# A change to a kernel

A Trainium2 kernel in raw Bass. Each change is traced through the code before it is run; then its result is given, and at the end why.

## The inputs

From the reference program:

~~~python
kernel_name = 'mk_prb_d1_jaxref_r4_7df91a'
_drawn_inputs = setup_inputs
def setup_inputs(seed: int=0):
    np.random.seed(seed)
    _w = jnp.asarray
    def _L0_attn_setup():
        import math
        import jax, jax.numpy as jnp
        import numpy as np
        IN_F, OUT_F, HID = (1024, 1024, 1024)
        WINDOW, STRIPES = (6, 3)
        def make_sparse_mask(n_in=IN_F, n_out=OUT_F, window=WINDOW, stripes=STRIPES):
            m = np.zeros((n_in, n_out), dtype=np.float32)
            stride = int(math.sqrt(n_in))
            for k in range(stripes):
                ps = stride * k
                for i in range(0, n_in, window):
                    m[ps + i:ps + i + window, i:i + window] = 1.0
            mb = m.astype(bool)
            return jnp.asarray((mb | mb.T).astype(np.float32))
        key = jax.random.key(seed)
        k1, k2, k3, k4 = jax.random.split(key, 4)
        scale = 1.0 / math.sqrt(IN_F)
        x = jax.random.normal(k1, (8, 192, IN_F), dtype=jnp.float32)
        w1 = jax.random.normal(k2, (HID, IN_F), dtype=jnp.float32) * scale
        w2 = jax.random.normal(k3, (OUT_F, HID), dtype=jnp.float32) * scale
        b2 = jax.random.normal(k4, (OUT_F,), dtype=jnp.float32) * scale
        return {'x': x, 'w1': w1, 'w2': w2, 'b2': b2, 'sparse_mask': make_sparse_mask()}
    _L0_attn_in = _L0_attn_setup()
    def _L0_ffn_setup():
        import jax, jax.numpy as jnp
        import numpy as np
        E4M3_MAX = 448.0
        E5M2_MAX = 57344.0
        EPS = 1e-12
        IN_FEATURES = 1024
        OUT_FEATURES = 1024
        BATCH, SEQ = (1, 512)
        def _amax_to_scale(amax, fp8_max):
            return fp8_max / jnp.maximum(amax, EPS)
        def _to_fp8_saturated(t, fp8_max, fp8_dtype):
            return jnp.clip(t, -fp8_max, fp8_max).astype(fp8_dtype)
        key = jax.random.key(seed)
        kx, kw, kb = jax.random.split(key, 3)
        x = jax.random.normal(kx, (BATCH, SEQ, IN_FEATURES), dtype=jnp.float32)
        weight = jax.random.normal(kw, (OUT_FEATURES, IN_FEATURES), dtype=jnp.float32) * 0.02
        bias = jax.random.normal(kb, (OUT_FEATURES,), dtype=jnp.float32) * 0.02
        return {'x': x, 'weight': weight, 'bias': bias}
    _L0_ffn_in = _L0_ffn_setup()
    _d = {'L0_attn_x': _L0_attn_in['x'], 'L0_attn_w1': _L0_attn_in['w1'], 'L0_attn_w2': _L0_attn_in['w2'], 'L0_attn_b2': _L0_attn_in['b2'], 'L0_attn_sparse_mask': _L0_attn_in['sparse_mask'], 'L0_ffn_weight': _L0_ffn_in['weight'], 'L0_ffn_bias': _L0_ffn_in['bias']}
    _x0 = _d['L0_attn_x']
    _d['L0_attn_x'] = jax.random.normal(jax.random.fold_in(jax.random.key(seed), 1), (8, 512, 1024), dtype=_x0.dtype)
    del _x0
    return _d
def setup_inputs(seed=0):
    import zlib
    import numpy as np
    out = dict(_drawn_inputs(seed))
    spreads = {}
    factors = {'L0_attn_b2': 4.58, 'L0_ffn_bias': 3.428}
    for name, (base, spread) in spreads.items():
        noise = np.random.default_rng([zlib.crc32(name.encode()), seed]).standard_normal(out[name].shape)
        drawn = base * np.exp(spread * noise) if base else spread * noise
        out[name] = jnp.asarray(drawn.astype(out[name].dtype))
    for name, factor in factors.items():
        out[name] = (out[name] * factor).astype(out[name].dtype)
    return out
~~~

## The kernel

This version passes the check below. Parts that the changes do not touch are left out, as marked.

~~~python
from contextlib import ExitStack
import concourse.bass as bass
from concourse import mybir
ALU = mybir.AluOpType
ACT = mybir.ActivationFunctionType
AX_X = mybir.AxisListType.X
F32 = mybir.dt.float32
F16 = mybir.dt.float16
E5M2 = mybir.dt.float8e5
U32 = mybir.dt.uint32
I32 = mybir.dt.int32
RMAX = bass.bass_isa.ReduceOp.max
RADD = bass.bass_isa.ReduceOp.add
P = 128
D = 1024
KB = D // P
HALF = 512
WINDOW, STRIPES = 6, 3
REACH = 32 * (STRIPES - 1) + WINDOW - 1
C0 = [max(0, P * b - REACH) for b in range(KB)]
C1 = [min(D, P * b + P + REACH) for b in range(KB)]
OFF = [sum(C1[a] - C0[a] for a in range(b)) for b in range(KB + 1)]
BAND = OFF[KB]
LN_EPS = 1e-5
AMAX_EPS = 1e-12
E4M3_MAX, E5M2_MAX = 448.0, 57344.0
XSCALE = 1024.0
ASCALE = 32768.0
A_TINY = 1e-20
E4M3_LOW = 2.0 ** -6
ROUND4 = 1.5 * 2.0 ** 20
EXP_BITS = 0x7F800000
A_AT = 4
KEEP_WARM = 3
WQ_COPY_AT = (14, 15, 16, 17, 18, 19, 20, 21)
SG = 4
FOLD_AT = 5
ACT_SUMS = ((0, 1, 2), (0, 1))
def sparse_linear_plus_fp8_linear(
    nc: bass.Bass,
    x: bass.AP,
# ... lines 42 to 48 left out
):
    x_rows = x.rearrange("b s d -> (b s) d").rearrange("(n p) d -> n p d", p=P)
    out_rows = out.rearrange("b s d -> (b s) d").rearrange("(n p) d -> n p d", p=P)
    NT = x_rows.shape[0]
    NG = NT // SG
# ... lines 54 to 56 left out
    mask_rows = mask.rearrange("(n p) d -> n p d", p=P)
    mask_pieces = mask.rearrange("r (h t) -> (r h) t", h=2).rearrange("(n p) t -> n p t", p=P)
    NM = mask_pieces.shape[0]
    assert NM == NT // 2 and NT % SG == 0
    with ExitStack() as ctx:
        def sb(name, shape, dt):
            return ctx.enter_context(nc.sbuf_tensor(name, shape, dt))
        def psum(name, shape, dt):
            return ctx.enter_context(nc.psum_tensor(name, shape, dt))
        def sem(name):
            return ctx.enter_context(nc.semaphore(name))
        x_all = sb("x_all", [P, NT, D], F32)
        w2_nat = x_all[:, 0:KB, :]
        w_raw = x_all[:, KB:2 * KB, :]
        w1_sb = x_all[:, 2 * KB:4 * KB:2, :]
        w2T = x_all[:, 2 * KB + 1:4 * KB:2, :]
# ... lines 73 to 76 left out
        def high_bytes(t, i):
            return t[:, i, :].bitcast(E5M2).rearrange("p (d two) -> p d two", two=2)[:, :, 1]
# ... lines 79 to 81 left out
        t1 = sb("t1", [P, 2, D], F32)
        band = t1[:, :, :].rearrange("p a d -> p (a d)")[:, 0:BAND]
        sq = [xs[:, 1, :], hl[:, 1, :].bitcast(F32)] \
            + [t[:, :, :].rearrange("p a d -> p (a d)").bitcast(F32) for t in (xqT, xq)]
        mask_piece = sb("mask_piece", [P, HALF], F32)
        junk = [mask_piece[:, 0:HALF // 2].bitcast(E5M2), mask_piece[:, HALF // 2:HALF].bitcast(E5M2)]
        fold = sb("fold", [P, 2, HALF], F32)
        Ah = sb("Ah", [P, BAND], F16)
        Al = sb("Al", [P, BAND], F16)
        wqT = sb("wqT", [P, KB, D], F16)
        b2_bc = sb("b2_bc", [P, D], F32)
        bias_bc = sb("bias_bc", [P, D], F32)
        wq_nat = [hlT[:, i, h * D:h * D + D] for i in range(2) for h in range(2)] \
            + [t[:, h * HALF:h * HALF + HALF].bitcast(F16) for t in (b2_bc, bias_bc) for h in range(2)]
        identF = sb("identF", [P, P], F32)
        identH = sb("identH", [P, P], F16)
        minus_half = sb("minus_half", [P, SG], F32)
        plus_half = sb("plus_half", [P, 1], F32)
        minus_d = sb("minus_d", [P, 2], F32)
        neg_mean = sb("neg_mean", [P, NT], F32)
# ... lines 102 to 105 left out
        maxsq = sb("maxsq", [P, NT], F32)
# ... lines 107 to 115 left out
        psT = psum("psT", [P, D], F32)
        psY = psum("psY", [P, D], F32)
        psF = psum("psF", [P, D], F32)
        psZ = psum("psZ", [P, D], F32)
        psW = psT[:, 0:HALF].bitcast(F16)
        psA = [ps[:, at:at + C1[b] - C0[b]] for b, (ps, at) in enumerate(
            [(psY, 0), (psY, HALF), (psF, 0), (psF, HALF), (psZ, 0), (psZ, HALF), (psT, HALF),
             (psY, C1[0] - C0[0])])]
# ... lines 124 to 130 left out
        band_loaded = sem("band_loaded")
        biases_loaded = sem("biases_loaded")
        x_loaded = [sem(f"x_loaded{j}") for j in range(SG)]
# ... lines 134 to 139 left out
        w_summed = sem("w_summed")
        w_rounded = sem("w_rounded")
        wq_transposed = sem("wq_transposed")
        wq_copied_a = sem("wq_copied_a")
        wq_copied_v = sem("wq_copied_v")
        w2_transposed = sem("w2_transposed")
        w2_copied_a = sem("w2_copied_a")
        w2_copied_v = sem("w2_copied_v")
        a_step = sem("a_step")
        a_masked = sem("a_masked")
        band_counted = sem("band_counted")
# ... lines 151 to 155 left out
        mean_a = sem("mean_a")
# ... lines 157 to 160 left out
        squared = sem("squared")
        row_max = sem("row_max")
# ... lines 163 to 218 left out
        def when_mask_leaves_band(eng):
            eng.wait_ge(flag_ready, 1)
            return eng.If(eng.value_load(flag[0:1, 0:1], min_val=0, max_val=1))
        def over_tiles(eng, period):
            period(0, 0, 0)
            period(1, 0, 1)
            with eng.Fori(1, NT // 2 - 1) as m:
                for j in range(2):
                    period(2 * m + j, m, j)
            period(NT - 2, NT // 2 - 1, 0)
            period(NT - 1, NT // 2 - 1, 1)
        def first(q):
            return isinstance(q, int) and q < 2
        def worked_out(eng, *values):
            for value in values:
                if not isinstance(value, int):
                    eng.to_reg(value)
        def last(q):
            return isinstance(q, int) and q == NT - 1
        @block.sync
        def _(sp):
# ... lines 240 to 243 left out
            def load_x(g, j):
                if not isinstance(g, int) or g > 0:
                    sp.wait_ge(x_loaded[j], 16 * g)
                sp.dma_start(x_all[:, SG * g + j, :], x_rows[SG * g + j]).then_inc(x_loaded[j], 16)
            for i in range(KB):
                sp.wait_ge(w2_transposed, i + 1)
                load_x(i // SG, i % SG)
            def load_behind_weight(i):
                sp.wait_ge(w_rounded, i + 1)
                load_x((KB + i) // SG, i % SG)
            for j in range(KB):
                sp.dma_start(w1_sb[:, j, :], w1_rows[j]).then_inc(w1_loaded[j], 16)
                load_behind_weight(j)
            for b in range(KB):
                sp.dma_start(band[:, OFF[b]:OFF[b + 1]], mask_rows[b, :, C0[b]:C1[b]])\
                    .then_inc(band_loaded, 16)
            for i in range(2 * KB):
                if i % 2 == 0:
                    sp.wait_ge(a_step, i // 2 + 1)
                load_x((2 * KB + i) // SG, i % SG)
            sp.wait_ge(wq_transposed, KB)
            sp.dma_start(b2_bc[:, :], b2.partition_broadcast(P)).then_inc(biases_loaded, 16)
            sp.dma_start(bias_bc[:, :], bias.partition_broadcast(P)).then_inc(biases_loaded, 16)
            def transpose_parts(q, par):
                worked_out(sp, q - 1, q + 1)
                sp.wait_ge(wq_transposed, KB)
                sp.wait_ge(xl_ready, q + 1)
                if not first(q):
                    sp.wait_ge(y_done, q - 1)
                sp.dma_start(hlT[:, par, :].rearrange("p (k r) -> p k r", r=P), hl[:, par, :],
                             transpose=True).then_inc(hlT_loaded[par], 16)
            def transpose_quantised(q, par):
                worked_out(sp, q - 1, q + 1)
                sp.wait_ge(row_max, NT)
                sp.wait_ge(xq_ready, q + 1)
                if not first(q):
                    sp.wait_ge(f_done, q - 1)
                sp.dma_start(xqT[:, par, :].rearrange("p (k r) -> p k r", r=P), xq[:, par, :],
                             transpose=True).then_inc(xqT_loaded[par], 16)
            def load_mask(m):
                if isinstance(m, int) and m == 0:
                    sp.wait_ge(squared, NT)
                else:
                    sp.wait_ge(mask_counted, m)
                sp.dma_start(mask_piece[:, :], mask_pieces[m]).then_inc(mask_loaded, 16)
            def store(q):
                sp.wait_ge(out_ready, q + 1)
                sp.dma_start(out_rows[q], x_all[:, q, :]).then_inc(stored, 16)
            def period(q, m, par):
                if not (isinstance(q, int) and q >= NT - 2):
                    transpose_parts(q + 2, par)
                if not last(q):
                    transpose_quantised(q + 1, 1 - par)
                if not (isinstance(q, int) and q == 0):
                    store(q - 1)
                if par == 1 and not last(q):
                    load_mask(m + 1)
# ... lines 301 to 309 left out
            def turns(n, turn):
                turn(0)
                with sp.Fori(1, n) as i:
                    turn(i)
            def later(i, signal, value):
                if not isinstance(i, int):
                    sp.wait_ge(signal, value)
            def weights(j):
                later(j, g_w2_copied, j)
                sp.dma_start(w1_sb[:, j, :], w1_rows[j]).then_inc(g_loaded, 16)
                sp.dma_start(w2_slot, w2_rows[j]).then_inc(g_loaded, 16)
            def mask_block(b):
                later(b, g_attn_masked, b)
                sp.dma_start(mask_slot, mask_rows[b]).then_inc(g_mask_loaded, 16)
            def tile(t):
                later(t, g_stored, 16 * t)
                sp.dma_start(x_slot, x_rows[t]).then_inc(g_x_loaded, 16)
                sp.wait_ge(g_sum, 3 * t + 3)
                sp.dma_start(out_rows[t], sum_slot).then_inc(g_stored, 16)
# ... lines 329 to 334 left out
        def _(pool):
# ... lines 336 to 346 left out
            pool.wait_ge(w_rowmax, 1)
            nc.gpsimd.partition_all_reduce(w_am, w_pm, P, RMAX).then_inc(w_amax, 1)
            for j in range(KB):
                pool.wait_ge(expo_ready, j + 1)
# ... lines 351 to 354 left out
                nc.gpsimd.tensor_tensor(wq_nat[j], w_raw[:, j, :], expo[j % 2],
                                        ALU.subtract).then_inc(w_rounded, 1)
            def step(g):
                cols = bass.ds(SG * g, SG)
                pool.wait_ge(var_ready, g + 1)
                nc.gpsimd.tensor_tensor(rs[:, cols], var_s[:, cols], minus_half[:, :], ALU.pow)\
                    .then_inc(stat_step, 1)
                pool.wait_ge(stat_step, 2 * g + 1)
                nc.gpsimd.tensor_tensor(nb[:, cols], neg_mean[:, cols], rs[:, cols], ALU.mult)\
                    .then_inc(stat_step, 1)
            WIDTHS = [HALF >> n for n in range(HALF.bit_length())]
            def means(g):
                pairs = bass.ds(SG * g + 2, 2)
                done = (len(WIDTHS) + 1) * (g - FOLD_AT) + 1
                worked_out(pool, done, 16 * g + 16)
                pool.wait_ge(w_rounded, KB)
                pool.wait_ge(x_loaded[2], 16 * g + 16)
                pool.wait_ge(x_loaded[3], 16 * g + 16)
                pool.wait_ge(fold_step, done)
                nc.gpsimd.tensor_tensor(fold[:, :, :], x_all[:, pairs, 0:HALF], x_all[:, pairs, HALF:D],
                                        ALU.add).then_inc(fold_step, 1)
                for n, w in enumerate(WIDTHS[1:]):
                    pool.wait_ge(fold_step, done + n + 1)
                    nc.gpsimd.tensor_tensor(fold[:, :, 0:w], fold[:, :, 0:w], fold[:, :, w:2 * w], ALU.add)\
                        .then_inc(fold_step, 1)
                pool.wait_ge(fold_step, done + len(WIDTHS))
                nc.gpsimd.tensor_tensor(neg_mean[:, pairs], fold[:, :, 0], minus_d[:, :], ALU.mult)\
                    .then_inc(mean_p, 1)
                pool.wait_ge(mean_p, g - FOLD_AT + 1)
                pool.sem_inc(fold_step, 1)
            with pool.Fori(0, FOLD_AT - 2) as g:
# ... lines 386 to 389 left out
            pool.wait_ge(a_rowmax, 1)
            nc.gpsimd.partition_all_reduce(a_am, a_pm, P, RMAX).then_inc(a_amax, 1)
            means(NG - 1)
            with pool.Fori(NG - 3, NG - 1) as g:
                step(g)
            pool.wait_ge(row_max, NT - 1)
            nc.gpsimd.memset(xqT[:, 0, :], 0.0).then_inc(xqT_zeroed, 1)
            pool.wait_ge(x_rowmax, 1)
            nc.gpsimd.partition_all_reduce(x_sq, x_pm, P, RMAX).then_inc(x_sqmax, 1)
            pool.wait_ge(x_sqmax, 1)
            nc.gpsimd.tensor_tensor(x_am, x_sq, plus_half[:, :], ALU.pow).then_inc(x_amax, 1)
            step(NG - 1)
            def add_bias(q):
                worked_out(pool, q, q + 1)
                pool.wait_ge(biases_loaded, 32)
                pool.wait_ge(xs_ready, q + 1)
                nc.gpsimd.tensor_tensor(x_all[:, q, :], x_all[:, q, :], bias_bc[:, :], ALU.add)\
                    .then_inc(bias_added, 1)
            def period(q, m, par):
                if not last(q):
                    add_bias(q + 1)
                    worked_out(pool, q, q + 1)
                    pool.wait_ge(biases_loaded, 32)
                    pool.wait_ge(gelu_ready, q + 1)
                    pool.wait_ge(bias_added, q + 1)
                    nc.gpsimd.tensor_tensor(x_all[:, q, :], x_all[:, q, :], t1[:, par, :], ALU.add)\
                        .then_inc(u_ready, 1)
            add_bias(0)
            over_tiles(pool, period)
            pool.wait_ge(off_ready, 1)
            nc.gpsimd.partition_all_reduce(off_any, off_cnt, P, RADD).then_inc(off_reduced, 1)
        @block.scalar
        def _(act):
            act.preload_act_table(ACT.Gelu)
            def copy_w2(j):
                act.wait_ge(w2_transposed, j + 1)
                act.activation(w2T[:, :, P * j:P * j + P],
                               (psT, psZ)[j % 2][:, :].rearrange("p (k t) -> p k t", k=KB),
                               ACT.Copy).then_inc(w2_copied_a, 1)
            def scale_w(j):
                act.activation(w_raw[:, j, :], w_raw[:, j, :], ACT.Copy, scale=ws).then_inc(w_scaled, 1)
            def copy_wq(i):
                j = WQ_COPY_AT.index(i)
                act.wait_ge(wq_transposed, j + 1)
                act.activation(wqT[:, :, P * j:P * j + P],
                               psW.rearrange("p (k t) -> p k t", k=KB),
                               ACT.Copy).then_inc(wq_copied_a, 1)
            act.wait_ge(w_scale, 1)
            for j in range(KB):
                scale_w(j)
                if j % 2 == 0:
                    copy_w2(j)
            def step(g):
                sums = ACT_SUMS[g >= FOLD_AT]
                before = len(ACT_SUMS[0]) * min(g, FOLD_AT) + len(ACT_SUMS[1]) * max(g - FOLD_AT, 0)
                def total(j):
                    act.wait_ge(x_loaded[j], 16 * (g + 1))
                    act.activation(junk[j % 2], x_all[:, SG * g + j, :], ACT.Copy, scale=-1.0 / D,
                                   accum_out=neg_mean[:, SG * g + j:SG * g + j + 1],
                                   saturate=False).then_inc(mean_a, 1)
                def square(j):
                    i = SG * g + j
                    if j in sums:
                        act.wait_ge(mean_a, before + sums.index(j) + 1)
                    else:
                        if g < FOLD_AT:
                            act.wait_ge(mean_v, g + 1)
                        else:
                            act.wait_ge(mean_p, g - FOLD_AT + 1)
                        act.wait_ge(x_loaded[j], 16 * (g + 1))
                    if g > 0:
                        act.wait_ge(row_max, i - SG + 1)
                    if j in sums or g >= FOLD_AT:
                        act.activation(sq[j], x_all[:, i, :], ACT.Square, bias=neg_mean[:, i:i + 1],
                                       accum_out=ssq[:, i:i + 1]).then_inc(squared, 1)
                    else:
                        act.activation(sq[j], x_all[:, i, :], ACT.Square, bias=neg_mean[:, i:i + 1])\
                            .then_inc(squared, 1)
                total(0)
                for j in range(SG):
                    if j + 1 in sums:
                        total(j + 1)
                    square(j)
                    if SG * g + j in WQ_COPY_AT[0::2]:
                        copy_wq(SG * g + j)
            for g in range(NG - 1):
                step(g)
            def normalise(q, par):
                if not first(q):
                    act.wait_ge(xl_ready, q - 1)
                    if isinstance(q, int) and q == 2:
                        act.wait_ge(x0_transposed, 1)
                    else:
                        act.wait_ge(xq_ready, q - 1)
                act.activation(xs[:, par, :], x_all[:, q, :], ACT.Identity,
                               scale=rs[:, bass.ds(q, 1)], bias=nb[:, bass.ds(q, 1)]).then_inc(xs_ready, 1)
            def high(q, m, par):
                act.wait_ge(xs_ready, q + 1)
                if not first(q):
                    act.wait_ge(hlT_loaded[par], 16 * m)
                act.activation(hl[:, par, 0:D], xs[:, par, :], ACT.Copy).then_inc(xh_ready, 1)
            def quantise(q, m, par):
                through = 16 * (m + par - 1)
                worked_out(act, through)
                act.wait_ge(x_scale, 1)
                if not isinstance(q, int) or q > 2:
                    act.wait_ge(xqT_loaded[par], through)
                act.activation(xq_high[par], xs[:, par, :], ACT.Copy, scale=x_mul, saturate=False)\
                    .then_inc(xq_ready, 1)
            def quantise_first():
                act.wait_ge(x_scale, 1)
                act.wait_ge(xqT_zeroed, 1)
                act.wait_ge(x0_transposed, 1)
                act.activation(high_bytes(xqT, 0), psT[:, :], ACT.Copy, scale=x_mul, saturate=False)\
                    .then_inc(xq_ready, 1)
# ... lines 505 to 518 left out
            def period(q, m, par):
                if not (isinstance(q, int) and q >= NT - 2):
                    if not (isinstance(q, int) and q == 0):
                        normalise(q + 2, par)
                        high(q + 2, m + 1, par)
                    quantise(q + 2, m + 1, par)
                act.wait_ge(t1_ready, q + 1)
                act.activation(t1[:, par, :], t1[:, par, :], ACT.Gelu).then_inc(gelu_ready, 1)
# ... lines 527 to 549 left out
        def _(dve):
            chain = [0]
            def then(ins):
                chain[0] += 1
                ins.then_inc(v_chain, 1)
                dve.wait_ge(v_chain, chain[0])
# ... lines 556 to 564 left out
            def exponent(j):
                dve.wait_ge(w_scaled, j + 1)
                if j >= 2:
                    dve.wait_ge(w_rounded, j - 1)
                nc.vector.tensor_scalar(expo[j % 2].bitcast(U32), w_raw[:, j, :].bitcast(U32),
                                        EXP_BITS, None, ALU.bitwise_and).then_inc(expo_step, 1)
                dve.wait_ge(expo_step, j + 1)
                nc.vector.tensor_scalar(expo[j % 2], expo[j % 2], E4M3_LOW, ROUND4,
                                        ALU.max, ALU.mult).then_inc(expo_ready, 1)
            exponent(0)
            exponent(1)
            for j in range(1, KB, 2):
# ... lines 577 to 579 left out
                nc.vector.tensor_copy(w2T[:, :, P * j:P * j + P],
                                      psZ[:, :].rearrange("p (k t) -> p k t", k=KB))\
                    .then_inc(w2_copied_v, 1)
            def sums(j, g):
                dve.wait_ge(x_loaded[j], 16 * (g + 1))
                for h in range(2):
                    nc.vector.bn_stats(bn[:, h, :], x_all[:, SG * g + j, HALF * h:HALF * h + HALF])\
                        .then_inc(bn_step, 1)
                dve.wait_ge(bn_step, 3 * g + 2)
            def mean(j, g):
                i = SG * g + j
                nc.vector.bn_aggr(mv[:, :], bn[:, :, :].rearrange("p a b -> p (a b)")).then_inc(bn_step, 1)
                dve.wait_ge(bn_step, 3 * g + 3)
                nc.vector.tensor_scalar(neg_mean[:, i:i + 1], mv[:, 0:1], -1.0, None, ALU.mult)\
                    .then_inc(mean_v, 1)
                nc.vector.tensor_scalar(ssq[:, i:i + 1], mv[:, 1:2], float(D), None, ALU.mult)\
                    .then_inc(ssq_v, 1)
            def maximum(i, j):
                dve.wait_ge(squared, i + 1)
                nc.vector.tensor_reduce(maxsq[:, bass.ds(i, 1)], sq[j], AX_X, ALU.max)\
                    .then_inc(row_max, 1)
                if isinstance(i, int) and i in WQ_COPY_AT[1::2]:
                    n = WQ_COPY_AT.index(i)
                    dve.wait_ge(wq_transposed, n + 1)
                    nc.vector.tensor_copy(wqT[:, :, P * n:P * n + P],
                                          psW.rearrange("p (k t) -> p k t", k=KB))\
                        .then_inc(wq_copied_v, 1)
            def variances(g):
                nc.vector.tensor_scalar(var_s[:, bass.ds(SG * g, SG)], ssq[:, bass.ds(SG * g, SG)],
                                        1.0 / D / XSCALE ** 2, LN_EPS / XSCALE ** 2,
                                        ALU.mult, ALU.add).then_inc(var_ready, 1)
            def early_step(g, exponents=()):
                sums(SG - 1, g)
                for j in exponents[:1]:
                    exponent(j)
                maximum(SG * g, 0)
                mean(SG - 1, g)
                for j in range(1, SG - 1):
                    maximum(SG * g + j, j)
                dve.wait_ge(ssq_v, g + 1)
                variances(g)
                maximum(SG * g + SG - 1, SG - 1)
                for j in exponents[1:]:
                    exponent(j)
            def step(g, between=None):
                for j in range(SG - 1):
                    maximum(SG * g + j, j)
                    if between and j == 1:
                        between()
                dve.wait_ge(squared, SG * g + SG)
                variances(g)
                if isinstance(g, int) and g == NG - 1:
                    dve.wait_ge(var_ready, NG)
                    nc.vector.reciprocal(m2[:, :], var_s[:, :]).then_inc(inv_ready, 1)
                maximum(SG * g + SG - 1, SG - 1)
            early_step(0, (4, 5))
            early_step(1, (6, 7))
            early_step(2)
            early_step(3)
            dve.wait_ge(band_loaded, 16 * KB)
            nc.vector.tensor_scalar(Ah[:, :], band, 0.0, None, ALU.not_equal, ALU.add,
                                    accum_out=band_cnt).then_inc(band_counted, 1)
            early_step(A_AT)
            step(A_AT + 1)
            dve.wait_ge(a_step, KB)
            for b in range(KB):
                nc.vector.tensor_tensor(band[:, OFF[b]:OFF[b + 1]], psA[b], band[:, OFF[b]:OFF[b + 1]],
                                        ALU.mult).then_inc(a_masked, 1)
            def attn_row_maxima():
                dve.wait_ge(a_masked, KB)
                nc.vector.tensor_reduce(a_pm, band, AX_X, ALU.max, apply_absolute_value=True)\
                    .then_inc(a_rowmax, 1)
# ... lines 652 to 654 left out
            then(nc.vector.reciprocal(a_mul, a_inv))
            nc.vector.tensor_scalar(y_mul, a_inv, 1.0 / XSCALE, None, ALU.mult).then_inc(a_scale, 1)
            nc.vector.tensor_scalar(Ah[:, :], band, a_mul, None, ALU.mult).then_inc(a_high, 1)
            dve.wait_ge(a_high, 1)
            nc.vector.scalar_tensor_tensor(out=Al[:, :], in0=band, scalar=a_mul, in1=Ah[:, :],
                                           op0=ALU.mult, op1=ALU.subtract).then_inc(a_split, 1)
            def low(q, par):
                dve.wait_ge(xh_ready, q + 1)
                nc.vector.tensor_tensor(hl[:, par, D:2 * D], xs[:, par, :], hl[:, par, 0:D], ALU.subtract)\
                    .then_inc(xl_ready, 1)
            low(0, 0)
            step(NG - 1)
            dve.wait_ge(row_max, NT)
            dve.wait_ge(inv_ready, 1)
            then(nc.vector.tensor_tensor(m2[:, :], maxsq[:, :], m2[:, :], ALU.mult))
            nc.vector.tensor_reduce(x_pm, m2[:, :], AX_X, ALU.max).then_inc(x_rowmax, 1)
            low(1, 1)
            dve.wait_ge(x_amax, 1)
# ... lines 673 to 679 left out
            def add_b2(q, par):
                dve.wait_ge(y_done, q + 1)
                if not first(q):
                    dve.wait_ge(u_ready, q - 1)
                nc.vector.scalar_tensor_tensor(out=t1[:, par, :], in0=ps_y[par][:, :], scalar=y_mul,
                                               in1=b2_bc[:, :], op0=ALU.mult, op1=ALU.add)\
                    .then_inc(t1_ready, 1)
            def finish(q, par, cols=slice(0, D)):
                dve.wait_ge(u_ready, q + 1)
                nc.vector.scalar_tensor_tensor(out=x_all[:, q, cols], in0=ps_f[par][:, cols],
                                               scalar=f_mul, in1=x_all[:, q, cols],
                                               op0=ALU.mult, op1=ALU.add).then_inc(out_ready, 1)
            def count_mask(m):
                dve.wait_ge(mask_loaded, 16 * (m + 1))
                if isinstance(m, int) and m == 0:
                    nc.vector.tensor_scalar(mask_piece[:, :], mask_piece[:, :], 0.0, None, ALU.not_equal,
                                            ALU.add, accum_out=all_cnt).then_inc(mask_counted, 1)
                else:
                    dve.wait_ge(cnt_added, m)
                    nc.vector.tensor_scalar(mask_piece[:, :], mask_piece[:, :], 0.0, None, ALU.not_equal,
                                            ALU.add, accum_out=new_cnt).then_inc(mask_counted, 1)
                    dve.wait_ge(mask_counted, m + 1)
                    nc.vector.tensor_tensor(all_cnt, all_cnt, new_cnt, ALU.add)\
                        .then_inc(cnt_added, 1)
            def period(q, m, par):
                if not (isinstance(q, int) and q >= NT - 2):
                    low(q + 2, par)
                if not (isinstance(q, int) and q == 0):
                    dve.wait_ge(f_done, q)
                    finish(q - 1, 1 - par)
                if not last(q):
                    add_b2(q + 1, 1 - par)
                if par == 0:
                    count_mask(m)
# ... lines 714 to 749 left out
        def _(pe):
            pe.wait_ge(const_ready, 4)
            for j in range(KB):
                pe.wait_ge(w2_loaded[j], 16)
                if j >= 2:
                    pe.wait_ge((w2_copied_a, w2_copied_v)[j % 2], j // 2)
                for k in range(KB):
                    ins = nc.tensor.transpose((psT, psZ)[j % 2][:, P * k:P * k + P],
                                              w2_nat[:, j, P * k:P * k + P], identF[:, :])
                ins.then_inc(w2_transposed, 1)
            pe.wait_ge(w2_copied_a, KB // 2)
            pe.wait_ge(w2_copied_v, KB // 2)
            def attn_blocks(k, blocks):
                for b in blocks:
                    ins = nc.tensor.matmul(psA[b], w1_sb[:, k, P * b:P * b + P],
                                           w2T[:, k, C0[b]:C1[b]], start=(k == 0), stop=(k == KB - 1))
                return ins
            for k in range(KB):
                pe.wait_ge(w1_loaded[k], 16)
                attn_blocks(k, range(0, 4))
            for k in range(KB):
                ins = attn_blocks(k, range(4, KB))
                ins.then_inc(a_step, 1)
                pe.wait_ge(w_rounded, k + 1)
                if k >= 1:
                    pe.wait_ge((wq_copied_v, wq_copied_a)[k % 2], (k + 1) // 2)
                for n in range(KB):
                    ins = nc.tensor.transpose(psW[:, P * n:P * n + P], wq_nat[k][:, P * n:P * n + P],
                                              identH[:, :])
                ins.then_inc(wq_transposed, 1)
            pieces = [[(b, max(C0[b], HALF * h), min(C1[b], HALF * h + HALF)) for b in range(KB)
                       if max(C0[b], HALF * h) < min(C1[b], HALF * h + HALF)] for h in range(2)]
            def attn(q, m, par):
                pe.wait_ge(hlT_loaded[par], 16 * (m + 1))
                if not first(q):
                    pe.wait_ge(t1_ready, q - 1)
                for h in range(2):
                    todo = [(b, lo, hi, part, A) for b, lo, hi in pieces[h]
                            for part, A in ((0, Ah), (0, Al), (D, Ah))]
                    for n, (b, lo, hi, part, A) in enumerate(todo):
                        at = OFF[b] + lo - C0[b]
                        ins = nc.tensor.matmul(ps_y[par][:, lo:hi],
                                               hlT[:, par, part + P * b:part + P * b + P],
                                               A[:, at:at + hi - lo], start=(n == 0),
                                               stop=(n == len(todo) - 1), skip_group_check=True)
                ins.then_inc(y_done, 1)
            def ffn(q, m, par):
                if isinstance(q, int) and q == 0:
                    pe.wait_ge(xq_ready, 1)
                else:
                    pe.wait_ge(xqT_loaded[par], 16 * (m + par))
                if not first(q):
                    pe.wait_ge(out_ready, q - 1)
                for h in range(2):
                    for k in range(KB):
                        ins = nc.tensor.matmul(ps_f[par][:, HALF * h:HALF * h + HALF],
                                               xqT[:, par, P * k:P * k + P],
                                               wqT[:, k, HALF * h:HALF * h + HALF],
                                               start=(k == 0), stop=(k == KB - 1))
                    if h == 1 or last(q):
                        ins.then_inc(f_done, 1)
            def period(q, m, par):
                if not (isinstance(q, int) and q == 0) and not last(q):
                    attn(q + 1, m + par, 1 - par)
                ffn(q, m, par)
                if isinstance(q, int) and q == 0:
                    attn(1, 0, 1)
            pe.wait_ge(a_masked, KB)
            pe.wait_ge(wq_copied_a, KB // 2)
            pe.wait_ge(wq_copied_v, KB // 2)
            pe.wait_ge(xs_ready, 1)
            for k in range(KB):
                ins = nc.tensor.transpose(psT[:, P * k:P * k + P], xs[:, 0, P * k:P * k + P], identF[:, :])
            ins.then_inc(x0_transposed, 1)
            pe.wait_ge(a_split, 1)
            attn(0, 0, 0)
            for n in range(KEEP_WARM):
# ... lines 827 to 829 left out
            with when_mask_leaves_band(pe):
                with pe.Fori(0, KB) as j:
                    pe.wait_ge(g_loaded, 32 * j + 32)
                    for k in range(KB):
                        ins = nc.tensor.transpose(psT[:, P * k:P * k + P], w2_slot[:, P * k:P * k + P],
                                                  identF[:, :])
                    ins.then_inc(g_w2_transposed, 1)
                pe.wait_ge(g_w2_copied, KB)
                with pe.Fori(0, KB) as b:
                    pe.wait_ge(g_w1_copied, b + 1)
                    for h in range(2):
                        for k in range(KB):
# ... lines 842 to 866 left out
_INS = ["L0_attn_x", "L0_attn_w1", "L0_attn_w2", "L0_attn_b2", "L0_attn_sparse_mask", "L0_ffn_weight",
        "L0_ffn_bias"]
_OUTS = [((8, 512, 1024), "float32")]
def kernel(**inputs):
# ... lines 871 to 876 left out
    for name in _INS:
        a = _np.ascontiguousarray(inputs[name])
        arrays[f"in_{name}_dram"] = a
        args.append(nc.dram_tensor(f"in_{name}_dram", a.shape, _mybir.dt.from_np(a.dtype), kind="ExternalInput").ap())
    for i, (shape, dtype) in enumerate(_OUTS):
        dt = _mybir.dt.from_np(_np.dtype(dtype))
        args.append(nc.dram_tensor(f"out_{i}_dram", shape, dt, kind="ExternalOutput").ap())
# ... lines 884 to 888 left out
~~~

## The check

Each version is built for the chip and then run in the instruction-level simulator with its race detector on. The run must end, and the outputs must be finite and agree with the reference within bounds. A version can fail by a data race, a semaphore race, a deadlock, NaN or inf, wrong values, a read of memory that it has not written, or a refusal by the build. The simulator fills memory that was never written with NaN and refuses most reads of bytes that still belong to an earlier tile. The race detector takes semaphore waits and drains, with what follows from them, as order. Queue order serves between TensorE's matmuls and transposes, except in the row-tile case below; on another engine it does not order a compute instruction's write after an earlier compute instruction's read, whatever the distance. It also counts as data races, when nothing orders them, two engines on one PSUM bank and 32-partition quadrant, reads included; two matmuls from different row tiles of one tiling mode into one bank and quadrant; and two Pool instructions in which different Q7 cores both read or both write the same 16 partitions, the cores being counted from each operand's start partition. A wait on an engine's compute instruction covers its earlier compute instructions. Most reads of SBUF or PSUM bytes last written under another tensor's name are refused, padding included.

## Change 1, to the kernel above

~~~diff
--- before.py
+++ after.py
@@ -30,12 +30,14 @@
 E4M3_LOW = 2.0 ** -6
 ROUND4 = 1.5 * 2.0 ** 20
 EXP_BITS = 0x7F800000
+BAND_BEHIND = 4
 A_AT = 4
 KEEP_WARM = 3
-WQ_COPY_AT = (14, 15, 16, 17, 18, 19, 20, 21)
+WQ_COPY_AT = (21, 22, 23, 24, 25, 26, 27, 28)
 SG = 4
 FOLD_AT = 5
-ACT_SUMS = ((0, 1, 2), (0, 1))
+ORDER = ((0, 2, 3, 1), (2, 3, 0, 1))
+ACT_SUMS = (3, 2)
 def sparse_linear_plus_fp8_linear(
     nc: bass.Bass,
     x: bass.AP,
@@ -117,7 +119,7 @@
         psY = psum("psY", [P, D], F32)
         psF = psum("psF", [P, D], F32)
         psZ = psum("psZ", [P, D], F32)
-        psW = psT[:, 0:HALF].bitcast(F16)
+        psW = [ps[:, at:at + HALF].bitcast(F16) for ps in (psT, psF) for at in (0, HALF)]
         psA = [ps[:, at:at + C1[b] - C0[b]] for b, (ps, at) in enumerate(
             [(psY, 0), (psY, HALF), (psF, 0), (psF, HALF), (psZ, 0), (psZ, HALF), (psT, HALF),
              (psY, C1[0] - C0[0])])]
@@ -140,8 +142,7 @@
         w_summed = sem("w_summed")
         w_rounded = sem("w_rounded")
         wq_transposed = sem("wq_transposed")
-        wq_copied_a = sem("wq_copied_a")
-        wq_copied_v = sem("wq_copied_v")
+        wq_copied = sem("wq_copied")
         w2_transposed = sem("w2_transposed")
         w2_copied_a = sem("w2_copied_a")
         w2_copied_v = sem("w2_copied_v")
@@ -254,9 +255,10 @@
             for j in range(KB):
                 sp.dma_start(w1_sb[:, j, :], w1_rows[j]).then_inc(w1_loaded[j], 16)
                 load_behind_weight(j)
-            for b in range(KB):
-                sp.dma_start(band[:, OFF[b]:OFF[b + 1]], mask_rows[b, :, C0[b]:C1[b]])\
-                    .then_inc(band_loaded, 16)
+                if j == BAND_BEHIND:
+                    for b in range(KB):
+                        sp.dma_start(band[:, OFF[b]:OFF[b + 1]], mask_rows[b, :, C0[b]:C1[b]])\
+                            .then_inc(band_loaded, 16)
             for i in range(2 * KB):
                 if i % 2 == 0:
                     sp.wait_ge(a_step, i // 2 + 1)
@@ -364,21 +366,21 @@
                     .then_inc(stat_step, 1)
             WIDTHS = [HALF >> n for n in range(HALF.bit_length())]
             def means(g):
-                pairs = bass.ds(SG * g + 2, 2)
+                pair = bass.ds(SG * g, 2)
                 done = (len(WIDTHS) + 1) * (g - FOLD_AT) + 1
                 worked_out(pool, done, 16 * g + 16)
                 pool.wait_ge(w_rounded, KB)
-                pool.wait_ge(x_loaded[2], 16 * g + 16)
-                pool.wait_ge(x_loaded[3], 16 * g + 16)
+                pool.wait_ge(x_loaded[0], 16 * g + 16)
+                pool.wait_ge(x_loaded[1], 16 * g + 16)
                 pool.wait_ge(fold_step, done)
-                nc.gpsimd.tensor_tensor(fold[:, :, :], x_all[:, pairs, 0:HALF], x_all[:, pairs, HALF:D],
+                nc.gpsimd.tensor_tensor(fold[:, :, :], x_all[:, pair, 0:HALF], x_all[:, pair, HALF:D],
                                         ALU.add).then_inc(fold_step, 1)
                 for n, w in enumerate(WIDTHS[1:]):
                     pool.wait_ge(fold_step, done + n + 1)
                     nc.gpsimd.tensor_tensor(fold[:, :, 0:w], fold[:, :, 0:w], fold[:, :, w:2 * w], ALU.add)\
                         .then_inc(fold_step, 1)
                 pool.wait_ge(fold_step, done + len(WIDTHS))
-                nc.gpsimd.tensor_tensor(neg_mean[:, pairs], fold[:, :, 0], minus_d[:, :], ALU.mult)\
+                nc.gpsimd.tensor_tensor(neg_mean[:, pair], fold[:, :, 0], minus_d[:, :], ALU.mult)\
                     .then_inc(mean_p, 1)
                 pool.wait_ge(mean_p, g - FOLD_AT + 1)
                 pool.sem_inc(fold_step, 1)
@@ -428,50 +430,43 @@
                                ACT.Copy).then_inc(w2_copied_a, 1)
             def scale_w(j):
                 act.activation(w_raw[:, j, :], w_raw[:, j, :], ACT.Copy, scale=ws).then_inc(w_scaled, 1)
-            def copy_wq(i):
-                j = WQ_COPY_AT.index(i)
-                act.wait_ge(wq_transposed, j + 1)
-                act.activation(wqT[:, :, P * j:P * j + P],
-                               psW.rearrange("p (k t) -> p k t", k=KB),
-                               ACT.Copy).then_inc(wq_copied_a, 1)
             act.wait_ge(w_scale, 1)
             for j in range(KB):
                 scale_w(j)
                 if j % 2 == 0:
                     copy_w2(j)
             def step(g):
+                order = ORDER[g >= FOLD_AT]
                 sums = ACT_SUMS[g >= FOLD_AT]
-                before = len(ACT_SUMS[0]) * min(g, FOLD_AT) + len(ACT_SUMS[1]) * max(g - FOLD_AT, 0)
-                def total(j):
-                    act.wait_ge(x_loaded[j], 16 * (g + 1))
-                    act.activation(junk[j % 2], x_all[:, SG * g + j, :], ACT.Copy, scale=-1.0 / D,
-                                   accum_out=neg_mean[:, SG * g + j:SG * g + j + 1],
-                                   saturate=False).then_inc(mean_a, 1)
-                def square(j):
-                    i = SG * g + j
-                    if j in sums:
-                        act.wait_ge(mean_a, before + sums.index(j) + 1)
+                before = ACT_SUMS[0] * min(g, FOLD_AT) + ACT_SUMS[1] * max(g - FOLD_AT, 0)
+                def total(n):
+                    i = SG * g + order[n]
+                    act.wait_ge(x_loaded[order[n]], 16 * (g + 1))
+                    act.activation(junk[n % 2], x_all[:, i, :], ACT.Copy, scale=-1.0 / D,
+                                   accum_out=neg_mean[:, i:i + 1], saturate=False).then_inc(mean_a, 1)
+                def square(n):
+                    i = SG * g + order[n]
+                    if n < sums:
+                        act.wait_ge(mean_a, before + n + 1)
                     else:
                         if g < FOLD_AT:
                             act.wait_ge(mean_v, g + 1)
                         else:
                             act.wait_ge(mean_p, g - FOLD_AT + 1)
-                        act.wait_ge(x_loaded[j], 16 * (g + 1))
+                        act.wait_ge(x_loaded[order[n]], 16 * (g + 1))
                     if g > 0:
-                        act.wait_ge(row_max, i - SG + 1)
-                    if j in sums or g >= FOLD_AT:
-                        act.activation(sq[j], x_all[:, i, :], ACT.Square, bias=neg_mean[:, i:i + 1],
+                        act.wait_ge(row_max, SG * (g - 1) + n + 1)
+                    if n < sums or g >= FOLD_AT:
+                        act.activation(sq[n], x_all[:, i, :], ACT.Square, bias=neg_mean[:, i:i + 1],
                                        accum_out=ssq[:, i:i + 1]).then_inc(squared, 1)
                     else:
-                        act.activation(sq[j], x_all[:, i, :], ACT.Square, bias=neg_mean[:, i:i + 1])\
+                        act.activation(sq[n], x_all[:, i, :], ACT.Square, bias=neg_mean[:, i:i + 1])\
                             .then_inc(squared, 1)
                 total(0)
-                for j in range(SG):
-                    if j + 1 in sums:
-                        total(j + 1)
-                    square(j)
-                    if SG * g + j in WQ_COPY_AT[0::2]:
-                        copy_wq(SG * g + j)
+                for n in range(SG):
+                    if n + 1 < sums:
+                        total(n + 1)
+                    square(n)
             for g in range(NG - 1):
                 step(g)
             def normalise(q, par):
@@ -594,57 +589,58 @@
                     .then_inc(mean_v, 1)
                 nc.vector.tensor_scalar(ssq[:, i:i + 1], mv[:, 1:2], float(D), None, ALU.mult)\
                     .then_inc(ssq_v, 1)
-            def maximum(i, j):
-                dve.wait_ge(squared, i + 1)
-                nc.vector.tensor_reduce(maxsq[:, bass.ds(i, 1)], sq[j], AX_X, ALU.max)\
-                    .then_inc(row_max, 1)
-                if isinstance(i, int) and i in WQ_COPY_AT[1::2]:
-                    n = WQ_COPY_AT.index(i)
-                    dve.wait_ge(wq_transposed, n + 1)
-                    nc.vector.tensor_copy(wqT[:, :, P * n:P * n + P],
-                                          psW.rearrange("p (k t) -> p k t", k=KB))\
-                        .then_inc(wq_copied_v, 1)
+            def maximum(g, n):
+                i = SG * g + ORDER[g >= FOLD_AT][n]
+                dve.wait_ge(squared, SG * g + n + 1)
+                nc.vector.tensor_reduce(maxsq[:, i:i + 1], sq[n], AX_X, ALU.max).then_inc(row_max, 1)
+                if SG * g + n in WQ_COPY_AT:
+                    j = WQ_COPY_AT.index(SG * g + n)
+                    dve.wait_ge(wq_transposed, j + 1)
+                    nc.vector.tensor_copy(wqT[:, :, P * j:P * j + P],
+                                          psW[j % 4].rearrange("p (k t) -> p k t", k=KB))\
+                        .then_inc(wq_copied, 1)
             def variances(g):
                 nc.vector.tensor_scalar(var_s[:, bass.ds(SG * g, SG)], ssq[:, bass.ds(SG * g, SG)],
                                         1.0 / D / XSCALE ** 2, LN_EPS / XSCALE ** 2,
                                         ALU.mult, ALU.add).then_inc(var_ready, 1)
             def early_step(g, exponents=()):
-                sums(SG - 1, g)
+                sums(ORDER[0][SG - 1], g)
                 for j in exponents[:1]:
                     exponent(j)
-                maximum(SG * g, 0)
-                mean(SG - 1, g)
+                maximum(g, 0)
+                mean(ORDER[0][SG - 1], g)
                 for j in range(1, SG - 1):
-                    maximum(SG * g + j, j)
+                    maximum(g, j)
                 dve.wait_ge(ssq_v, g + 1)
                 variances(g)
-                maximum(SG * g + SG - 1, SG - 1)
+                maximum(g, SG - 1)
                 for j in exponents[1:]:
                     exponent(j)
             def step(g, between=None):
                 for j in range(SG - 1):
-                    maximum(SG * g + j, j)
+                    maximum(g, j)
                     if between and j == 1:
                         between()
                 dve.wait_ge(squared, SG * g + SG)
                 variances(g)
-                if isinstance(g, int) and g == NG - 1:
+                if g == NG - 1:
                     dve.wait_ge(var_ready, NG)
                     nc.vector.reciprocal(m2[:, :], var_s[:, :]).then_inc(inv_ready, 1)
-                maximum(SG * g + SG - 1, SG - 1)
+                maximum(g, SG - 1)
             early_step(0, (4, 5))
             early_step(1, (6, 7))
             early_step(2)
-            early_step(3)
             dve.wait_ge(band_loaded, 16 * KB)
             nc.vector.tensor_scalar(Ah[:, :], band, 0.0, None, ALU.not_equal, ALU.add,
                                     accum_out=band_cnt).then_inc(band_counted, 1)
-            early_step(A_AT)
-            step(A_AT + 1)
+            early_step(3)
+            dve.wait_ge(band_counted, 1)
             dve.wait_ge(a_step, KB)
             for b in range(KB):
                 nc.vector.tensor_tensor(band[:, OFF[b]:OFF[b + 1]], psA[b], band[:, OFF[b]:OFF[b + 1]],
                                         ALU.mult).then_inc(a_masked, 1)
+            (early_step if A_AT < FOLD_AT else step)(A_AT)
+            step(A_AT + 1)
             def attn_row_maxima():
                 dve.wait_ge(a_masked, KB)
                 nc.vector.tensor_reduce(a_pm, band, AX_X, ALU.max, apply_absolute_value=True)\
@@ -759,23 +755,21 @@
                 ins.then_inc(w2_transposed, 1)
             pe.wait_ge(w2_copied_a, KB // 2)
             pe.wait_ge(w2_copied_v, KB // 2)
-            def attn_blocks(k, blocks):
-                for b in blocks:
-                    ins = nc.tensor.matmul(psA[b], w1_sb[:, k, P * b:P * b + P],
-                                           w2T[:, k, C0[b]:C1[b]], start=(k == 0), stop=(k == KB - 1))
-                return ins
             for k in range(KB):
                 pe.wait_ge(w1_loaded[k], 16)
-                attn_blocks(k, range(0, 4))
-            for k in range(KB):
-                ins = attn_blocks(k, range(4, KB))
+                for b in range(KB):
+                    ins = nc.tensor.matmul(psA[b], w1_sb[:, k, P * b:P * b + P], w2T[:, k, C0[b]:C1[b]],
+                                           start=(k == 0 and b != KB - 1), stop=(k == KB - 1),
+                                           skip_group_check=True)
                 ins.then_inc(a_step, 1)
-                pe.wait_ge(w_rounded, k + 1)
-                if k >= 1:
-                    pe.wait_ge((wq_copied_v, wq_copied_a)[k % 2], (k + 1) // 2)
-                for n in range(KB):
-                    ins = nc.tensor.transpose(psW[:, P * n:P * n + P], wq_nat[k][:, P * n:P * n + P],
-                                              identH[:, :])
+            pe.wait_ge(a_masked, KB)
+            for j in range(KB):
+                pe.wait_ge(w_rounded, j + 1)
+                if j >= 4:
+                    pe.wait_ge(wq_copied, j - 3)
+                for k in range(KB):
+                    ins = nc.tensor.transpose(psW[j % 4][:, P * k:P * k + P],
+                                              wq_nat[j][:, P * k:P * k + P], identH[:, :])
                 ins.then_inc(wq_transposed, 1)
             pieces = [[(b, max(C0[b], HALF * h), min(C1[b], HALF * h + HALF)) for b in range(KB)
                        if max(C0[b], HALF * h) < min(C1[b], HALF * h + HALF)] for h in range(2)]
@@ -814,9 +808,7 @@
                 ffn(q, m, par)
                 if isinstance(q, int) and q == 0:
                     attn(1, 0, 1)
-            pe.wait_ge(a_masked, KB)
-            pe.wait_ge(wq_copied_a, KB // 2)
-            pe.wait_ge(wq_copied_v, KB // 2)
+            pe.wait_ge(wq_copied, KB)
             pe.wait_ge(xs_ready, 1)
             for k in range(KB):
                 ins = nc.tensor.transpose(psT[:, P * k:P * k + P], xs[:, 0, P * k:P * k + P], identF[:, :])
~~~

### Trace

1. Hunks in order.
- Constants: BAND_BEHIND=4, WQ_COPY_AT=21..28, ORDER, ACT_SUMS as counts.
- `psW` becomes four banks: psT 0, psT 1, psF 0, psF 1.
- Semaphores `wq_copied_a` and `wq_copied_v` become `wq_copied`.
- sync: the band DMAs move behind `load_behind_weight(4)`.
- Pool `means`: tiles 4g, 4g+1 in place of 4g+2, 4g+3.
- scalar: `copy_wq` removed; `step` walks positions n with tile `order[n]`.
- vector: `maximum(g, n)`, all eight wq copies, early steps reordered around the masking.
- tensor: one k loop over eight blocks, then transposes over four banks; later waits merged.

2. Geometry. REACH=69. The block widths are 197, then 266 six times, then 197, so BAND=1990. psA[0] is psY 0:197 and psA[7] is psY 197:394, in the same bank; the other six have banks of their own. NT=32, NG=8.

3. Does `start=(k == 0 and b != KB - 1)` leave block 7 accumulating on garbage? At k=0, b=0 starts with M=128, which clears the bits of psY's first bank on all four quadrants; the Trainium skill's PSUM page says `first_mm` clears a whole bank and only the bits. Block 7 then writes columns 197:394 without start, finds clear bits and overwrites. At k=1 both groups add, and at k=7 both are complete. With start=True on block 7, block 0's bits would have been lost; the False prevents this. Each k of w1_sb and w2T holds a full contraction slice, so the sums match the old ones.

4. x loads over w1_sb and w2T. Tile 16+2k overlays `w1_sb[:, k]` and tile 17+2k overlays `w2T[:, k]`. The wait is `a_step >= k+1`, and a_step now rises after block 7 of k, the last reader of either slice. For k=0, a_step 1 frees tiles 16 and 17; for k=7, a_step 8 frees 30 and 31. This is ordered.

5. PSUM after the products. The vector engine reads psA only after `a_step >= 8`, and TensorE's next instruction waits `a_masked >= 8`. So psT's second bank (psA[6]) and psF (psA[2], psA[3]) are free before the transposes. w2's use of psT and psZ ended behind w2_copied_a/v, both 4. The eight transpose outputs of one j together are 1024 fp16, 2 KiB, one bank, with unit step.

6. wq ring. j=0..3 fill banks 0..3 without a copy wait. j=4 waits wq_copied 1, which is the copy of bank 0. j=7 waits wq_copied 4, the copy of bank 3. The vector copy j waits wq_transposed j+1. While copy 1 reads psT's second bank, TensorE may write psT's first: a different bank. At the end `wq_copied >= 8` precedes both the x0 transposes into psT and `ffn` reading wqT. The removed later `a_masked` wait is implied by the earlier one on the same queue.

7. Copy positions. 21..23 are g=5, n=1..3; 24..27 are g=6; 28 is g=7, n=0. Each is reached once. The transposes need w_rounded 8 and a_masked 8, both before step 5 on vector, so copies 0..3 cannot wait on themselves; copy 4 needs copy 0 only.

8. Could this close a cycle through sync? wq_transposed 8 needs wq_copied 4 at position 24; sync then stalls, but every x load is already queued. Biases and hlT transposes are needed only after that. The x0 transpose now waits on position 28, i.e. squared 29, which needs scalar's step 7. Scalar's lines 505 to 518 are left out: if `normalise(2)` with its x0_transposed wait stood before step 7, it would cycle. Printed: `quantise_first` waits x_scale, which follows row_max 32, so the final squares precede at least that. The placement of normalise(2) is not shown.

9. Early progress. Vector's early_step(0) needs x tiles 0..3, which come behind w2_transposed. Exponents 4, 5 and 6, 7 sit in early steps 0 and 1, so w_rounded reaches 8 and group 3 loads. Band DMAs wait only for w_rounded 5. early_step(3) runs before `a_step`; scalar's fourth position there waits mean_v 4, which vector gives after maximum(3,0), whose squared 13 is position 0. early_step(4) needs group 4, released by a_step alone. No cycle appears.

10. Band moved earlier: who else uses t1? Printed users are gelu, add_b2 and band, all later. `expo` is defined in omitted lines. If it were in t1, the DMA after w_rounded 5 would race with exponents 5..7. All lines from t1 through neg_mean are printed and hold no such alias. The omitted line is not guessed at.

11. Band in place. The count reads band and writes Ah; the masking overwrites band. The added `dve.wait_ge(band_counted, 1)` orders that write after the read, as does band_loaded 128 for the DMA.

12. Position order. For g<5 the order is 0,2,3,1: scalar totals tiles 0,2,3, and vector takes `ORDER[0][3]`=1 for bn_stats, neg_mean and ssq. For g>=5 the order is 2,3,0,1: scalar totals 2,3 and Pool's pair is 0,1. Every neg_mean column has exactly one writer. `before`: g=0→0, g=4→12, g=5→15, g=7→19; total n gives before+n+1, which square n waits for. Tile 1 at g<5 waits mean_v g+1; n=2,3 at g>=5 wait mean_p g-4, as Pool supplies.

13. sq reuse. Square n of group g waits row_max 4(g-1)+n+1, the reduce of position n in g-1. At g=1, n=0 it waits 1; at g=7, n=3 it waits 28. Reduce n waits squared 4g+n+1. Pool's memset of xqT[:,0] waits row_max 31, covering position 2 of g=7, the last xqT user.

14. junk: total 2 reuses junk[0] after square 0 waited for total 0, and a new group follows waits on all earlier totals.

15. Variances. early_step has passed maximum(g, 2), so squared 4g+3 covers tiles 0,2,3, and ssq_v g+1 covers tile 1. In step, squared 4g+4 covers all. maxsq columns take i from ORDER, matching m2's column order.

16. Pool fold. x_loaded[0] and [1] at 16g+16 are the counts for tiles 4g and 4g+1; shapes are unchanged. Positions needing mean_p are still n=2,3, so scalar's dependence on Pool keeps its shape.

17. Weighing. No printed line gives a fault. The riskiest access is block 7's unstarted accumulation beside block 0, closed by block 0's start earlier in k=0; next is psW over psA banks, closed by `pe.wait_ge(a_masked, KB)`. Residual doubt lies in the unseen expo alias and the place of normalise(2). The version is expected to pass.

Verdict before the run: it passes the check (chance of passing: 77 in 100).

### Result

The version passed the check.

## Why change 1 passed

A near version failed with a data race:

~~~text
RaceCondition: Single-core race (core 0)
WRITE(t1) without proper synchronization with prior op READ(t1) which is DVE instruction #72, but this WRITE is only synchronized with DVE instructions through #67.
Prior Instruction I-1196 : DVE TensorScalarPtr wait:S[band_loaded]>=128 out=[dt.float16@Ah_set:[[1990, 128], [1, 1990]], dt.float32@sc_set+15:[[24, 128], [1, 1]]] in=[dt.float32@t1_set:[[2048, 128], [1, 1990]], 0] op0=AluOpType.not_equal reverse0=False op1=AluOpType.add reverse1=False apply_transpose=False is_tensor_scalar_addr=False is_scalar_tensor_tensor=False is_tensor_tensor_scan=False negate_second_output=False  update:S[band_counted]++1
[cut]
~~~

From that version to this one (the hunks that bear on the fault; 11 others are left out):

~~~diff
--- before.py
+++ after.py
@@ -610,39 +605,40 @@
                                         ALU.mult, ALU.add).then_inc(var_ready, 1)
             def early_step(g, exponents=()):
-                sums(SG - 1, g)
+                sums(ORDER[0][SG - 1], g)
                 for j in exponents[:1]:
                     exponent(j)
-                maximum(SG * g, 0)
-                mean(SG - 1, g)
+                maximum(g, 0)
+                mean(ORDER[0][SG - 1], g)
                 for j in range(1, SG - 1):
-                    maximum(SG * g + j, j)
+                    maximum(g, j)
                 dve.wait_ge(ssq_v, g + 1)
                 variances(g)
-                maximum(SG * g + SG - 1, SG - 1)
+                maximum(g, SG - 1)
                 for j in exponents[1:]:
                     exponent(j)
             def step(g, between=None):
                 for j in range(SG - 1):
-                    maximum(SG * g + j, j)
+                    maximum(g, j)
                     if between and j == 1:
                         between()
                 dve.wait_ge(squared, SG * g + SG)
                 variances(g)
-                if isinstance(g, int) and g == NG - 1:
+                if g == NG - 1:
                     dve.wait_ge(var_ready, NG)
                     nc.vector.reciprocal(m2[:, :], var_s[:, :]).then_inc(inv_ready, 1)
-                maximum(SG * g + SG - 1, SG - 1)
+                maximum(g, SG - 1)
             early_step(0, (4, 5))
             early_step(1, (6, 7))
             early_step(2)
-            early_step(3)
             dve.wait_ge(band_loaded, 16 * KB)
             nc.vector.tensor_scalar(Ah[:, :], band, 0.0, None, ALU.not_equal, ALU.add,
                                     accum_out=band_cnt).then_inc(band_counted, 1)
+            early_step(3)
+            dve.wait_ge(band_counted, 1)
             dve.wait_ge(a_step, KB)
             for b in range(KB):
                 nc.vector.tensor_tensor(band[:, OFF[b]:OFF[b + 1]], psA[b], band[:, OFF[b]:OFF[b + 1]],
                                         ALU.mult).then_inc(a_masked, 1)
-            early_step(A_AT)
+            (early_step if A_AT < FOLD_AT else step)(A_AT)
             step(A_AT + 1)
             def attn_row_maxima():
~~~

The easiest place to break is the band in place. The count reads `band`, which is t1, and the masking overwrites `band` on the same engine. The check's rule decides: queue order off TensorE does not order a write after an earlier read, while a wait on an engine's compute instruction covers its earlier compute instructions.

The near version issued the count, then only `dve.wait_ge(a_step, KB)`, then the masking. `a_step` comes from TensorE. The message says exactly this: the WRITE of t1 was synchronized with DVE only through #67, while the READ was #72, with `update:S[band_counted]++1`.

The passing version puts `early_step(3)` after the count and adds `dve.wait_ge(band_counted, 1)`. By the check's rule either closes the pair: inside `early_step(3)`, `dve.wait_ge(bn_step, 3 * g + 2)` waits for 11, met by bn_stats issued after the count. Each alone was not run.

In the kernel before the change, `early_step(A_AT)` and `step(A_AT + 1)` stood between count and masking, and their waits on later DVE instructions gave the same cover.

Block 7 beside block 0 in psY is a second place, kept by `b != KB - 1` in the start flag, since the Trainium skill's PSUM page says a start clears the bits of the whole bank.

On a chip. No chip run of this version is shown, and a pass in the simulator leaves that open.

The trace in hindsight. The forecast was right, and step 11 decided it by the `band_counted` wait, though it did not note that `early_step(3)` also orders the pair.

Step 9 is false in "released by a_step alone" and "wait only for w_rounded 5": `load_x` also waits `x_loaded[j]`, so tile 16 needs `x_loaded[0]` at 64, and the band DMAs queue behind tile 12's wait for 48. Step 10 is false in "Printed users are gelu, add_b2 and band": Pool's add of `t1[:, par, :]` is a fourth, also later.

Steps 8 and 10 left open the place of `normalise(2)` and an `expo` alias, both on left-out lines; the pass shows no deadlock or race from either. Step 7 assumed vector's left-out call for g=6.

To carry over. When instructions between an in-place buffer's read and its overwrite on one non-TensorE engine are moved away, check that a wait on that engine's own read or on a later compute instruction of it, an explicit drain, or what follows from these, still stands between them.
